# A change to a kernel

A Trainium2 kernel in raw Bass. Each change is traced through the code before it is run; then its result is given, and at the end why.

## The inputs

From the reference program:

~~~python
kernel_name = 'mk_xattn_ffn_d2_seqx_r8_34bc14'
~~~

The reference program's inputs, by name, type and shape:

~~~text
x: float32 [1, 1024, 128]
ctx_1024: float32 [1, 6404, 128]
mask_BxS2_ik0: int32 [1, 6404]
L0_xattn_Wq: float32 [128, 128]
L0_xattn_bq: float32 [128]
L0_xattn_Wk: float32 [128, 128]
L0_xattn_bk: float32 [128]
L0_xattn_Wv: float32 [128, 128]
L0_xattn_bv: float32 [128]
L0_ffn_norm_scale: float32 [128]
L0_ffn_wg: float32 [128, 16]
L0_ffn_bg: float32 [16]
L0_ffn_w1: float32 [16, 128, 256]
L0_ffn_b1: float32 [16, 256]
L0_ffn_w2: float32 [16, 128, 128]
L0_ffn_b2: float32 [16, 128]
L1_xattn_ln_l_w: float32 [128]
L1_xattn_ln_l_b: float32 [128]
L1_xattn_ln_c_w: float32 [128]
L1_xattn_ln_c_b: float32 [128]
L1_xattn_Wq: float32 [128, 1024]
L1_xattn_Wkv: float32 [128, 2048]
L1_xattn_Wo: float32 [1024, 128]
L1_xattn_bo: float32 [128]
L1_ffn_Wg: float32 [128, 8]
L1_ffn_We: float32 [8, 128, 128]
~~~

## The kernel

This version passes the check below. Parts that the changes do not touch are left out, as marked.

~~~python
import math
from contextlib import ExitStack
import concourse.bass as bass
from concourse import mybir
F32 = mybir.dt.float32
F16 = mybir.dt.float16
BF16 = mybir.dt.bfloat16
I32 = mybir.dt.int32
ALU = mybir.AluOpType
ACT = mybir.ActivationFunctionType
AX = mybir.AxisListType
P = 128
SQ = 1024
QT = SQ // P
SK = 6404
KT = -(-SK // P)
KC = -(-SK // 512)
KT4 = 4 * KC
KPAD = KT4 * P
LAST = SK - (KT - 1) * P
D = 128
H = 16
W0 = 8
QUADS = H // 4
D1 = 64
VW = 2 * D1 + 1
# ... lines 27 to 33 left out
EPS = 1e-5
LIMIT = 7.0
ALPHA = 1.702
MASKED = -10000.0
NO_KEY = -30000.0
CLIP = 11.0
SA = 16.0
SW = 256.0
SCORE = SA * SA
MASK_ROW = 24
MAX_ROW = 25
EXP_HI = math.exp(CLIP + SHIFT1)
EXP_LO = math.exp(-CLIP + SHIFT1)
WINDOW = 4
SPREAD = -MASKED - 200.0
ENTRY_SPREAD = 0.98 * SPREAD / 2 * SCORE / W0
C_ID = 0
C_ROWSEL = C_ID + P
C_NLOW_K = C_ROWSEL + 4
C_NLOW_Q = C_NLOW_K + 1
C_ADD_K = C_NLOW_Q + 1
C_ADD_Q = C_ADD_K + 1
C_MASKROW = C_ADD_Q + 1
C_TRI = C_MASKROW
C_LN = C_TRI + E0 * E0
C_VROW = C_LN + 4
C_N = C_VROW + 1
EW = 3 * P + 2
EWBUF = 4
ARENA = 39984
W1_AT = 18240
PROJ = 3 * KC + 2
AHEAD = 3
def build(nc, x, ctx, ctx_t, mask, consts, mask_sel, w0, b0, bv0, norm_scale, wg0, bg0, ew0, b2,
          ln1, w1, wo, bo, wg1, we1, out):
    with ExitStack() as stack:
        def sb(name, shape, dt):
            return stack.enter_context(nc.sbuf_tensor(name, shape, dt))
        def psum(name, shape, dt):
            return stack.enter_context(nc.psum_tensor(name, shape, dt))
        def sem(name):
            return stack.enter_context(nc.semaphore(name))
        cst = sb("cst", [P, C_N], F32)
        cn_hi = sb("cn_hi", [P, KPAD], F16)
        cn_lo = sb("cn_lo", [P, KPAD], F16)
        probs = sb("probs", [P, 2, SQ], F32)
        xres = sb("xres", [P, QT, D], F32)
        xhat = sb("xhat", [P, QT, D], F32)
        small = sb("small", [P, 1792], F32)
        arena = sb("arena", [P, ARENA], F32)
        class Region:
            def __init__(self, of, at=0):
                self.of, self.at = of, at
            def take(self, n, dt=F32):
                words = n if dt in (F32, I32) else -(-n // 2)
                v = self.of[:, self.at:self.at + words]
                self.at += words
                return v if dt == F32 else v.bitcast(dt)
        r = Region(arena)
        cT_hi = r.take(KPAD, F16)
        cT_lo = r.take(KPAD, F16)
        v0_at = r.at
        v0 = r.take(KT4 * H * (VW0 + 1), F16).rearrange("p (t h w) -> p t h w", h=H, w=VW0 + 1)
        w0_hi = r.take(2 * 512 + D, F16)
        w0_lo = r.take(2 * 512 + D, F16)
        xT_hi = r.take(SQ, F16)
        xT_lo = r.take(SQ, F16)
        msel = r.take(KC * P, F16)[0:KC, :]
        mask_rows = r.take(512, F16)[0:KC, :]
        qz_at = r.at
        qz = r.take(H * SQ, F16).rearrange("p (h n) -> p h n", h=H)
        ks_at = r.at
        ks = r.take(QUADS * KPAD, F16).rearrange("p (g n) -> p g n", g=QUADS)
        assert r.at <= ARENA
        r = Region(arena, ks_at)
        c_raw = r.take(KT4 * D).rearrange("p (t d) -> p t d", d=D)
        cT = r.take(KPAD)
        r = Region(arena, qz_at)
        xb = r.take(2 * 512).rearrange("p (b n) -> p b n", b=2)
        yf = r.take(2 * 512).rearrange("p (b n) -> p b n", b=2)
        cbn = r.take(KT4 * 6).rearrange("p (t s) -> p t s", s=6)
        r = Region(arena, v0_at)
        mask_i = r.take(512, I32)[0:KC, :]
        msel_f = r.take(KC * P)[0:KC, :]
        r = Region(arena)
        probs0 = [probs[:, 0, :], probs[:, 1, :], r.take(SQ), r.take(SQ)]
        plow0 = [r.take(SQ, F16), r.take(SQ, F16)]
        w0f = probs[:, :, :].rearrange("p b n -> p (b n)")[:, 0:2 * 512 + D]
        kf = probs[:, :, :].rearrange("p b (c n) -> p (b c) n", n=512)
        qtmp = xhat[:, 0:4, :].rearrange("p t d -> p (t d)").bitcast(F16)
        mp = probs[:, :, :].rearrange("p b n -> p (b n)")[:, 0:KC * H * QT].rearrange(
            "p (c h q) -> p c h q", h=H, q=QT)
        maxsel = xhat[:, :, :].rearrange("p (b t) d -> p b t d", b=2)
        h0 = xhat
        r = Region(arena)
        fT = r.take(SQ)
        ewb = r.take(EWBUF * EW).rearrange("p (b n) -> p b n", b=EWBUF)
        fab = r.take(7 * SQ)
        fa, fb, fsig = ([fab[:, (2 * i + j) * SQ:(2 * i + j + 1) * SQ] for j in range(2)] for i in range(3))
        fs = fab[:, 6 * SQ:7 * SQ]
        xn = r.take(QT * D).rearrange("p (t d) -> p t d", d=D)
        gT = r.take(SQ)[0:E0, :]
        b2s = r.take(D)[0:E0, :]
        nscale = r.take(D)
        wg0s = r.take(E0)
        bg0s = r.take(E0)
        bos = r.take(D)
        assert r.at <= W1_AT
        r = Region(arena, W1_AT)
        w1_hi = r.take(2 * H * P + H * D1, F16)
        w1_lo = r.take(2 * H * P + H * D1, F16)
        w1f_at = r.at
        w1f = r.take(2 * H * P + H * D1)
        r = Region(arena, w1f_at)
        wos = r.take(8 * D).rearrange("p (c n) -> p c n", c=8)
        we1s = r.take(E1 * D)
        xT1 = r.take(SQ)
        bo1 = r.take(D)
        wg1s = r.take(E1)
        r = Region(arena, w1f_at + 2 * H * P + H * D1)
        lat_hi = r.take(SQ, F16)
        lat_lo = r.take(SQ, F16)
        q1_hi = r.take(2 * SQ, F16).rearrange("p (b n) -> p b n", b=2)
        q1_lo = r.take(2 * SQ, F16).rearrange("p (b n) -> p b n", b=2)
        v1b = r.take(KT4 * (VW + 1), F16).rearrange("p (t w) -> p t w", w=VW + 1)
        probs1 = [probs[:, 0, :], probs[:, 1, :], r.take(SQ), r.take(SQ)]
        proj_f = r.take(4 * 256).rearrange("p (b n) -> p b n", b=4)
        acc_f = r.take(QT * VW).rearrange("p (q w) -> p q w", w=VW)
        acc_s = r.take(QT * D1).rearrange("p (q w) -> p q w", w=D1)
        assert r.at <= ARENA, r.at
        plow1 = [xhat[:, 4 * b:4 * b + 4, :].rearrange("p t d -> p (t d)").bitcast(F16) for b in range(2)]
        r = Region(arena)
        k1 = r.take(2 * KPAD, F16).rearrange("p (b n) -> p b n", b=2)
        v1a = r.take(KT4 * (VW + 1), F16).rearrange("p (t w) -> p t w", w=VW + 1)
        o1 = r.take(QT * H * D1).rearrange("p (t n) -> p t n", t=QT)
        assert r.at <= W1_AT, r.at
        v1 = [v1a, v1b]
        oT = arena[:, 0:8 * SQ].rearrange("p (c n) -> p c n", c=8)
        wk1_hi, wk1_lo = (w[:, 0:H * P].rearrange("p (h n) -> p h n", h=H) for w in (w1_hi, w1_lo))
        wq1_hi, wq1_lo = (w[:, H * P:2 * H * P].rearrange("p (h n) -> p h n", h=H) for w in (w1_hi, w1_lo))
# ... lines 174 to 187 left out
        mx = r.take(H * QT)
# ... lines 189 to 210 left out
        def rowsel(j):
            return cst[:, C_ROWSEL + j:C_ROWSEL + j + 1]
        S = psum("S", [P, 2, SQ], F32)
        A = psum("A", [P, 4, 512], F32)
        S4 = S[:, :, :].rearrange("p b (c n) -> p (b c) n", n=512)
        T4 = A[:, :, :]
        M4 = [S4[:, 0:2, :], S4[:, 2:4, :], T4[:, 0:2, :], T4[:, 2:4, :]]
        ld_cst = sem("ld_cst")
        ld_x = sem("ld_x")
# ... lines 220 to 245 left out
        k0_f = sem("k0_f")
        k0_hi = sem("k0_hi")
        k0_done = sem("k0_done")
        v0_psum = sem("v0_psum")
        v0_done = sem("v0_done")
        v0_hi = sem("v0_hi")
        v0_ones = sem("v0_ones")
        q0_psum = sem("q0_psum")
        q0_f = sem("q0_f")
        q0_done = sem("q0_done")
        bounds_ready = sem("bounds_ready")
        boundsT_ready = sem("boundsT_ready")
        window_ready = sem("window_ready")
        mx_psum = sem("mx_psum")
        mx_read = sem("mx_read")
        maxsel_ready = sem("maxsel_ready")
        maxT_ready = sem("maxT_ready")
        maxT_read = sem("maxT_read")
        scores_ready = [sem("scores_ready0"), sem("scores_ready1")]
        exp_done = [sem("exp_done0"), sem("exp_done1")]
        clipped = sem("clipped")
        low_ready = [sem("low_ready0"), sem("low_ready1")]
        pv_done = [sem("pv_done0"), sem("pv_done1")]
        acc_zero = sem("acc_zero")
        acc_read = sem("acc_read")
        acc_copied = sem("acc_copied")
        acc_rec = sem("acc_rec")
        acc_summed = sem("acc_summed")
        head_done = sem("head_done")
        v1_last = sem("v1_last")
        w1_split = sem("w1_split")
# ... lines 277 to 307 left out
        PIECE = KPAD // 4
        block = stack.enter_context(nc.Block())
        @block.sync
        def _(sp):
# ... lines 312 to 318 left out
            for dst, src in ((b2s, b2), (nscale, norm_scale), (wg0s, wg0), (bg0s, bg0)):
                sp.dma_start(dst, src).then_inc(ld_ffn0, 16)
            for b in range(EWBUF):
                sp.dma_start(ewb[:, b, :], ew0[b, :, :]).then_inc(ld_ew[b], 16)
# ... lines 323 to 329 left out
            for dst, src in ((wos, wo), (we1s, we1), (bo1, bo), (wg1s, wg1)):
                sp.dma_start(dst, src).then_inc(ld_end, 16)
            sp.wait_ge(out_ready, 1)
            sp.dma_start(out.rearrange("(t p) d -> p t d", p=P), xres[:, :, :]).then_inc(stored, 16)
# ... lines 334 to 337 left out
            def step(ins):
                steps[0] += 1
                ins.then_inc(pool_step, 1)
                pool.wait_ge(pool_step, steps[0])
            nc.gpsimd.memset(c_raw[:, KT - 1:KT4, :], 0.0).then_inc(raw_zeroed, 1)
            pool.sem_inc(cn_done, 2)
            def cn_low(c, b):
                n = bass.ds(512 * c, 512)
                pool.wait_ge(yf_ready, c + 3)
                pool.wait_ge(cn_done, c + 2)
                nc.gpsimd.tensor_tensor(cn_lo[:, n], yf[:, b, :], cn_hi[:, n], ALU.subtract).then_inc(cn_done, 1)
# ... lines 349 to 359 left out
            def low(n, o, f, h):
                pool.wait_ge(proj_done, n + 3)
                pool.wait_ge(proj_read, n + 2)
                nc.gpsimd.tensor_tensor(o, f, h, ALU.subtract).then_inc(proj_done, 1)
# ... lines 364 to 420 left out
        def act_sqrt(act, n, std, var):
            act.wait_ge(var_ready, n)
            nc.scalar.activation(std, var, ACT.Sqrt).then_inc(std_ready, 1)
        @block.scalar
        def _(act):
            for dst, src, s in ((w0f, w0, ld_w0), (b0s, b0, ld_b0), (bvs, bv0, ld_b0),
                                (mask_i, mask, ld_mask), (msel_f, mask_sel, ld_mask), (cT, ctx_t, ld_ctx_t)):
                act.dma_start(dst, src).then_inc(s, 16)
            act_sqrt(act, 1, xstd, xvar)
            act.wait_ge(hatT_ready, 1)
            nc.scalar.activation(xT_hi, S[:, 0, :], ACT.Copy, scale=SA).then_inc(hatT_copied, 1)
            act.wait_ge(ld_ctx_t, 16)
            for i in range(4):
                nc.scalar.activation(cT_hi[:, i * PIECE:(i + 1) * PIECE], cT[:, i * PIECE:(i + 1) * PIECE],
                                     ACT.Copy, scale=SA).then_inc(cT_hi_ready, 1)
            act_sqrt(act, 2, cstd, cvar)
            act.sem_inc(yf_ready, 2)
            def scaled(c, b):
                act.wait_ge(tr_done, c + 3)
                act.wait_ge(cn_done, c + 1)
                nc.scalar.activation(cn_hi[:, bass.ds(512 * c, 512)], S4[:, b, :], ACT.Identity, bias=ln1c[:, 3:4],
                                     scale=ln1c[:, 2:3])
                nc.scalar.activation(yf[:, b, :], S4[:, b, :], ACT.Identity, bias=ln1c[:, 3:4],
                                     scale=ln1c[:, 2:3]).then_inc(yf_ready, 1)
            with act.Fori(0, KC // 2) as i:
                for b in range(2):
                    scaled(2 * i + b, b)
            scaled(KC - 1, 0)
            for g in range(QUADS):
                act.wait_ge(q0_psum, g + 1)
                if g >= 2:
                    act.wait_ge(q0_done, g - 1)
                nc.scalar.activation(probs[:, g % 2, :], S[:, g % 2, :], ACT.Identity, bias=qkcol[:, g:g + 1],
                                     scale=SA / (SA * SW * math.sqrt(W0))).then_inc(q0_f, 1)
            act.sem_inc(k0_f, 4)
            act.sem_inc(exp_done[0], 2)
            def attention0(C0, NC):
                with act.Fori(0, NC) as c:
                    for g in range(QUADS):
                        act.wait_ge(k0_psum, 4 * c + g + 1)
                        act.wait_ge(k0_done, 4 * c + g + 1)
                        nc.scalar.activation(kf[:, g, :], S4[:, g, :], ACT.Identity, bias=qkcol[:, QUADS + g:QUADS + g + 1],
                                             scale=1.0 / SW).then_inc(k0_f, 1)
                    for u in range(4):
                        act.wait_ge(v0_psum, 4 * c + u + 1)
                        nc.scalar.activation(v0[:, 4 * (C0 + c) + u, :, W0:2 * W0],
                                             T4[:, u, 0:D].rearrange("p (h w) -> p h w", w=W0),
                                             ACT.Copy, scale=1.0 / SW).then_inc(v0_hi, 1)
                nc.scalar.preload_act_table(ACT.Exp)
                act.wait_ge(mx_read, 4 * NC * H + 4)
                act.wait_ge(maxT_read, 8)
                with act.Fori(0, NC * H) as n:
                    for u in range(4):
                        g = 4 * n + u
                        act.wait_ge(scores_ready[0], g + 1)
                        act.wait_ge(pv_done[0], g + 1)
                        nc.scalar.activation(probs0[u], S[:, u % 2, :], ACT.Exp, scale=1.0 / SCORE)\
                            .then_inc(exp_done[0], 1)
            act.wait_ge(q0_done, QUADS)
            act.wait_ge(window_ready, 1)
            with act.If(act.value_load(window[0:1, :], min_val=0, max_val=1) > 0):
                attention0(KC - WINDOW, WINDOW)
            with act.Else():
                attention0(0, KC)
            act_sqrt(act, 3, xstd, xvar)
# ... lines 486 to 493 left out
            with act.Fori(0, E0 // EWBUF) as i:
                for b in range(EWBUF):
# ... lines 496 to 503 left out
                    act.wait_ge(a_ready, e + 1)
                    nc.scalar.activation(fsig[b % 2], fa[b % 2], ACT.Sigmoid, scale=ALPHA).then_inc(sig_ready, 1)
            act_sqrt(act, 5, xstd, xvar)
            act_sqrt(act, 6, xstd, xvar)
            act.wait_ge(hatT_ready, 3)
            nc.scalar.activation(probs[:, 0, :], S[:, 0, :], ACT.Identity, bias=ln1c[:, 1:2],
                                 scale=ln1c[:, 0:1]).then_inc(latf_ready, 1)
            nc.scalar.preload_act_table(ACT.Exp)
            def evacuate(n, out_hi, scale, width, at, bank, rows=P):
                act.wait_ge(proj_psum, n + 1)
                src = T4[0:rows, bank, 0:width]
                f = proj_f[0:rows, :, :].rearrange("p b n -> p (b n)")[:, at:at + width]
                nc.scalar.activation(out_hi, src if len(out_hi.shape) == 2 else src.rearrange(
                    "p (t w) -> p t w", w=D1), ACT.Copy, scale=scale).then_inc(proj_hi, 1)
                nc.scalar.activation(f, src, ACT.Copy, scale=scale).then_inc(proj_read, 1)
            def k1_slot(n, c, half, b, bank):
                act.wait_ge(proj_done, n + 3 - half)
                evacuate(n, k1[:, b, bass.ds(512 * c + 256 * half, 256)], 1.0 / SW, 256, 256 * half,
                         bank)
            def v1_slot(n, c, b, last, bank):
# ... lines 524 to 531 left out
                nc.scalar.activation(o[0:LAST, 4 * c + 2, D1:2 * D1], T4[0:LAST, bank, 2 * D1:3 * D1], ACT.Copy,
                                     scale=1.0 / SW).then_inc(proj_hi, 1)
                nc.scalar.activation(proj_f[:, 2, 0:3 * D1], T4[:, bank, 0:3 * D1], ACT.Copy,
                                     scale=1.0 / SW).then_inc(proj_read, 1)
            def q1_slot(n, half, b, bank):
                act.wait_ge(proj_done, n + 3)
                evacuate(n, q1_hi[:, b, half * 512:half * 512 + 512], 1.0 / SW, 512, 0, bank)
            def slots1(h, b, c, u, first=None, last=False, early=False):
                n = h * PROJ + 3 * c + (2 if first is None else first)
                bank = 3 - u if early else 3
                if u < 2:
                    k1_slot(n + u, c, u, b, bank)
                elif u == 2:
                    v1_slot(n + 2, c, b, last, bank)
                elif first is not None:
                    q1_slot(n + 3, first, b, bank)
            def exp1(g, u):
                act.wait_ge(scores_ready[1], g + 1)
                act.wait_ge(pv_done[1], g + 1)
                nc.scalar.activation(probs1[u % 4], S[:, u % 2, :], ACT.Exp, bias=shift1,
                                     scale=1.0 / (SCORE * math.sqrt(D1))).then_inc(exp_done[1], 1)
            def copy_sums(h):
                act.wait_ge(pv_done[1], (h + 1) * KT4 + 4)
                act.wait_ge(head_done, h + 1)
                for k in range(3):
                    q = slice(3 * k, min(3 * k + 3, QT))
                    w = (q.stop - q.start) * VW
                    last = nc.scalar.copy(acc_f[:, q, :], T4[:, k, 0:w].rearrange("p (q w) -> p q w", w=VW))
                last.then_inc(acc_copied, 1)
            def head1(h, hb, first_head=False, last_head=False):
                def chunk(c, first=None, last=False):
                    for u in range(4):
                        if first == 0 and u == 0 and not first_head:
                            copy_sums(h - 1)
                        if not last_head:
                            slots1(h + 1, 1 - hb, c, u, first, last)
                        if not (last and last_head and u >= 4 - AHEAD):
                            exp1(h * KT4 + 4 * c + u + AHEAD, u + AHEAD)
# ... lines 570 to 603 left out
        def _(pe):
            def transposes(n, src, dst):
                pe.wait_ge(hat_ready, n)
                for t in range(QT):
                    last = nc.tensor.transpose(dst[:, t * P:(t + 1) * P], src[:, t, :], ident)
                last.then_inc(hatT_ready, 1)
            def split_product(o, l_hi, l_lo, r_hi, r_lo, **kw):
                nc.tensor.matmul(o, l_hi, r_hi, start=True, stop=False, **kw)
                nc.tensor.matmul(o, l_lo, r_hi, start=False, stop=False, **kw)
                return nc.tensor.matmul(o, l_hi, r_lo, start=False, stop=True, **kw)
# ... lines 614 to 617 left out
            def ctx_transposes(c, b):
                pe.wait_ge(xb_ready, c + 1)
                pe.wait_ge(yf_ready, c + 1)
                for u in range(4):
                    last = nc.tensor.transpose(S4[:, b, u * P:(u + 1) * P], xb[:, b, u * P:(u + 1) * P], ident)
                last.then_inc(tr_done, 1)
# ... lines 624 to 639 left out
            def hi(p, q):
                return p[:, q * P:(q + 1) * P].bitcast(BF16)[:, 1::2]
# ... lines 642 to 645 left out
            def attention0(C0, NC):
                pe.wait_ge(cT_hi_ready, 5)
                with pe.Fori(0, NC) as c:
                    for g in range(QUADS):
                        pe.wait_ge(k0_f, 4 * c + g + 1)
                        chunk = bass.ds(512 * (C0 + c), 512)
                        w = slice(512 + g * P, 512 + (g + 1) * P)
                        nc.tensor.matmul(S4[:, g, :], w0_hi[:, w], cT_hi[:, chunk], start=True, stop=False)
                        nc.tensor.matmul(S4[:, g, :], w0_lo[:, w], cT_hi[:, chunk], start=False, stop=False)
                        nc.tensor.matmul(S4[:, g, :], w0_hi[:, w], cT_lo[:, chunk], start=False, stop=False)
                        nc.tensor.matmul(S4[:, g, :], msel[:, bass.ds(P * (C0 + c), P)], mask_rows, start=False,
                                         stop=True).then_inc(k0_psum, 1)
                    for u in range(4):
                        pe.wait_ge(v0_done, 4 * c + u + 1)
                        tile = bass.ds(512 * (C0 + c) + u * P, P)
                        nc.tensor.matmul(T4[:, u, 0:D], cT_hi[:, tile], w0_hi[:, 1024:1024 + D], start=True, stop=False)
                        nc.tensor.matmul(T4[:, u, 0:D], cT_hi[:, tile], w0_lo[:, 1024:1024 + D], start=False, stop=False)
                        nc.tensor.matmul(T4[:, u, 0:D], cT_lo[:, tile], w0_hi[:, 1024:1024 + D], start=False,
                                         stop=True).then_inc(v0_psum, 1)
                pe.wait_ge(k0_done, 4 * NC + 4)
                with pe.Fori(0, H) as h:
                    with pe.Fori(0, NC) as c:
                        for k in range(4):
                            pe.wait_ge(mx_read, (h * NC + c) * 4 + k + 1)
                            for m in range(2):
                                last = nc.tensor.matmul(M4[k][:, m, :], qz[:, h, (2 * k + m) * P:(2 * k + m + 1) * P],
                                                        ks[:, h // 4, bass.ds(512 * (C0 + c), 512)], start=True, stop=True)
                            last.then_inc(mx_psum, 1)
                for n in range(8):
                    pe.wait_ge(maxsel_ready, n + 1)
                    if n >= 4:
                        pe.wait_ge(maxT_read, n - 3)
                    for u in range(4):
                        last = nc.tensor.transpose(S4[:, n % 4, u * P:(u + 1) * P], maxsel[:, n % 2, u, :], ident)
                    last.then_inc(maxT_ready, 1)
                def scores0(g, u, quad, h, t):
                    pe.wait_ge(exp_done[0], g + 1)
                    for half in range(2):
                        last = nc.tensor.matmul(S[:, u % 2, half * 512:half * 512 + 512], ks[:, quad, bass.ds(P * t, P)],
                                                qz[:, h, half * 512:half * 512 + 512], start=True, stop=True)
                    last.then_inc(scores_ready[0], 1)
                def pv0(g, u, h, t, a):
                    pe.wait_ge(low_ready[0], g + 1)
                    for q in range(QT):
                        o = T4[:, a, q * VW0:(q + 1) * VW0]
                        nc.tensor.matmul(o, hi(probs0[u], q), v0[:, t, h, 0:VW0], start=False, stop=False,
                                         skip_group_check=True)
                        last = nc.tensor.matmul(o[:, W0:VW0], plow0[u % 2][:, q * P:(q + 1) * P], v0[:, t, h, W0:VW0],
                                                start=False, stop=False, skip_group_check=True)
                    last.then_inc(pv_done[0], 1)
                pe.sem_inc(pv_done[0], 4)
                pe.wait_ge(maxT_read, 8)
                pe.wait_ge(v0_done, 4 * NC + 4)
                pe.wait_ge(v0_ones, 1)
                for u in range(AHEAD):
                    scores0(u, u, 0, 0, 4 * C0 + u)
                def quad0(quad, last_quad):
                    for j in range(4):
                        h = quad * 4 + j
                        def chunk(c, last):
                            for u in range(4):
                                g = 4 * (h * NC + c) + u
                                t = 4 * (C0 + c) + u
                                if not last or u < 4 - AHEAD:
                                    scores0(g + AHEAD, u + AHEAD, quad, h, t + AHEAD)
                                elif j < 3 or not last_quad:
                                    scores0(g + AHEAD, u + AHEAD, quad + (j == 3), h + 1, 4 * C0 + u + AHEAD - 4)
                                if not last and u == 0:
                                    pe.wait_ge(acc_zero, h + 1)
                                pv0(g, u, h, t, j % 2)
                        with pe.Fori(0, NC - 1) as c:
                            chunk(c, False)
                        chunk(NC - 1, True)
                with pe.Fori(0, QUADS - 1) as quad:
                    quad0(quad, False)
# ... lines 721 to 742 left out
            def expert_h(e, b, i):
                pe.wait_ge(ld_ew[b], 16 * i + 16)
                pe.wait_ge(h_read, e + 1)
                for ab in range(2):
                    for half in range(2):
                        n = slice(half * 512, half * 512 + 512)
                        last = nc.tensor.matmul(S[:, ab, n], ewb[:, b, ab * P:(ab + 1) * P], fT[:, n],
                                                start=True, stop=True)
                last.then_inc(h_ready, 1)
            def expert_y(e, b):
                pe.wait_ge(s_ready, e + 3)
                pe.wait_ge(y_added, e + 1)
                for t in range(QT):
                    last = nc.tensor.matmul(T4[:, t // 4, (t % 4) * P:(t % 4 + 1) * P], fs[:, t * P:(t + 1) * P],
                                            ewb[:, b, 2 * P:3 * P], start=True, stop=True)
                last.then_inc(y_ready, 1)
# ... lines 759 to 773 left out
            def free_bank(n, u, early):
                if not early:
                    pe.wait_ge(proj_read, n + 1)
                elif isinstance(n, int) and n < 3:
                    pe.wait_ge(proj_read, 1)
                else:
                    pe.wait_ge(proj_read, n - 1)
                return T4[:, 3 - u if early else 3, :]
            def k1_slot(h, n, c, half, early):
                bank = free_bank(n, half, early)
                k = bass.ds(512 * c + 256 * half, 256)
                split_product(bank[:, 0:256], wk1_hi[:, h, :], wk1_lo[:, h, :], cn_hi[:, k], cn_lo[:, k])\
                    .then_inc(proj_psum, 1)
            def v1_slot(h, n, c, last, early):
                bank = free_bank(n, 2, early)
                for u in range(3 if last else 4):
                    t = bass.ds(512 * c + P * u, P)
                    o = bank[:, u * D1:(u + 1) * D1]
                    nc.tensor.matmul(o, cn_hi[:, t], wv1_hi[:, h, :], start=(u == 0), stop=False, skip_group_check=True)
                    nc.tensor.matmul(o, cn_hi[:, t], wv1_lo[:, h, :], start=False, stop=False, skip_group_check=True)
                    end = nc.tensor.matmul(o, cn_lo[:, t], wv1_hi[:, h, :], start=False, stop=True,
                                           skip_group_check=True)
                end.then_inc(proj_psum, 1)
            def q1_slot(h, n, half, early):
                bank = free_bank(n, 3, early)
                k = slice(half * 512, half * 512 + 512)
                split_product(bank, wq1_hi[:, h, :], wq1_lo[:, h, :], lat_hi[:, k], lat_lo[:, k])\
                    .then_inc(proj_psum, 1)
            def slots1(h, c, u, first=None, last=False, early=False):
                n = h * PROJ + 3 * c + (2 if first is None else first)
                if u < 2:
                    k1_slot(h, n + u, c, u, early)
                elif u == 2:
                    v1_slot(h, n + 2, c, last, early)
                elif first is not None:
                    q1_slot(h, n + 3, first, early)
            def scores1(g, u, hb, t):
                pe.wait_ge(exp_done[1], g + 1)
                for half in range(2):
                    n = slice(half * 512, half * 512 + 512)
                    k = k1[:, hb, bass.ds(P * t, P)]
                    nc.tensor.matmul(S[:, u % 2, n], k, q1_hi[:, hb, n], start=True, stop=False)
                    last = nc.tensor.matmul(S[:, u % 2, n], k, q1_lo[:, hb, n], start=False, stop=True)
                last.then_inc(scores_ready[1], 1)
            def pv1(g, u, hb, t, first):
                pe.wait_ge(low_ready[1], g + 1)
                for q in range(QT):
                    at = (q % 3) * VW
                    o = T4[:, q // 3, at:at + VW]
                    nc.tensor.matmul(o, hi(probs1[u], q), v1[hb][:, t, 0:VW], start=(first and q % 3 == 0),
                                     stop=False, skip_group_check=True)
                    last = nc.tensor.matmul(o[:, D1:VW], plow1[u % 2][:, q * P:(q + 1) * P], v1[hb][:, t, D1:VW],
                                            start=False, stop=False, skip_group_check=True)
                last.then_inc(pv_done[1], 1)
# ... lines 828 to 895 left out
        def _(dve):
            steps = [0]
            norms = [0]
            def step(ins):
                steps[0] += 1
                ins.then_inc(dve_step, 1)
                dve.wait_ge(dve_step, steps[0])
            def finish_stats(st, tmp, mean, var):
                step(nc.vector.tensor_tensor(mean, st[:, :, 1], st[:, :, 4], ALU.add))
                step(nc.vector.tensor_tensor(tmp, st[:, :, 1], st[:, :, 4], ALU.subtract))
                step(nc.vector.tensor_scalar(mean, mean, 0.5, None, ALU.mult))
                step(nc.vector.tensor_scalar(tmp, tmp, 0.5, None, ALU.mult))
                step(nc.vector.tensor_tensor(tmp, tmp, tmp, ALU.mult))
                step(nc.vector.tensor_tensor(var, st[:, :, 2], st[:, :, 5], ALU.add))
                step(nc.vector.tensor_scalar(var, var, 1.0 / D, EPS, ALU.mult, ALU.add))
                return nc.vector.tensor_tensor(var, var, tmp, ALU.add)
            def row_stats(src):
                for t in range(QT):
                    last = nc.vector.bn_stats(bst[:, t, :], src[:, t, :])
                step(last)
            def rsqrt_var(ins, std, out_rstd):
                norms[0] += 1
                ins.then_inc(var_ready, 1)
                dve.wait_ge(std_ready, norms[0])
                step(nc.vector.reciprocal(out_rstd, std))
            def layer_norm(src, dst, ready=None):
                row_stats(src)
                rsqrt_var(finish_stats(bst, stat[:, 0:QT], xmean, xvar), xstd, xrstd)
                for t in range(QT):
                    last = nc.vector.tensor_scalar(dst[:, t, :], src[:, t, :], xmean[:, t:t + 1], xrstd[:, t:t + 1],
                                                   ALU.subtract, ALU.mult)
                if ready:
                    last.then_inc(ready, 1)
                else:
                    step(last)
# ... lines 931 to 959 left out
            def normalized(c, b):
                dve.wait_ge(tr_done, c + 1)
                for u in range(4):
                    t = 4 * c + u
                    last = nc.vector.tensor_scalar(xb[:, b, u * P:(u + 1) * P], c_raw[:, t, :], cmean[:, bass.ds(t, 1)],
                                                   crstd[:, bass.ds(t, 1)], ALU.subtract, ALU.mult)
                last.then_inc(xb_ready, 1)
# ... lines 967 to 976 left out
            for g in range(QUADS):
# ... lines 978 to 981 left out
                step(nc.vector.scalar_tensor_tensor(out=qtmp, in0=qtmp, scalar=cst[:, C_NLOW_Q:C_NLOW_Q + 1],
                                                    in1=probs[:, g % 2, :], op0=ALU.mult, op1=ALU.add))
                nc.vector.tensor_reduce(qbound[:, g:g + 1], qtmp, AX.X, ALU.max, apply_absolute_value=True)
                for j in range(4):
                    last = nc.vector.tensor_scalar(qz[:, 4 * g + j, :], qtmp, rowsel(j), None, ALU.mult)
                last.then_inc(q0_done, 1)
            dve.wait_ge(q0_done, QUADS)
            step(nc.vector.tensor_reduce(decide[:, 0:1], qbound, AX.X, ALU.max))
            nc.vector.tensor_scalar(bounds[:, 3:4], decide[:, 0:1], cst[:, C_VROW:C_VROW + 1], None, ALU.mult)\
                .then_inc(bounds_ready, 1)
            dve.wait_ge(boundsT_ready, 1)
            for j, (start, end, op) in enumerate(((0, KC - WINDOW, ALU.max), (KC - WINDOW, KC, ALU.max),
                                                  (P, 2 * P, ALU.add), (2 * P, 3 * P, ALU.max),
                                                  (3 * P, 4 * P, ALU.max))):
                last = nc.vector.tensor_reduce(decide[0:1, j:j + 1], S4[0:1, 0, start:end], AX.X, op)
            step(last)
            before, inside, weighted, bias, query, key, x_ok, y_ok = (decide[0:1, j:j + 1] for j in range(8))
# ... lines 999 to 1005 left out
            def attention0(C0, NC):
                dve.wait_ge(cT_hi_ready, 4)
                n = slice(512 * C0, 512 * (C0 + NC))
                nc.vector.scalar_tensor_tensor(out=cT_lo[:, n], in0=cT[:, n], scalar=SA, in1=cT_hi[:, n],
                                               op0=ALU.mult, op1=ALU.subtract).then_inc(cT_hi_ready, 1)
                dve.wait_ge(cT_hi_ready, 5)
                with dve.Fori(0, NC) as c:
                    n = bass.ds(512 * (C0 + c), 512)
                    for g in range(QUADS):
                        dve.wait_ge(k0_f, 4 * c + g + 5)
                        nc.vector.tensor_copy(ks[:, g, n], kf[:, g, :]).then_inc(k0_hi, 1)
                    for g in range(QUADS):
                        dve.wait_ge(k0_hi, 4 * c + g + 1)
                        nc.vector.scalar_tensor_tensor(out=ks[:, g, n], in0=ks[:, g, n], scalar=cst[:, C_NLOW_K:C_NLOW_K + 1],
                                                       in1=kf[:, g, :], op0=ALU.mult, op1=ALU.add).then_inc(k0_done, 1)
                    for u in range(4):
                        v = v0[:, 4 * (C0 + c) + u, :, :]
                        dve.wait_ge(v0_hi, 4 * c + u + 1)
                        nc.vector.scalar_tensor_tensor(out=v[:, :, 0:W0], in0=T4[:, u, 0:D].rearrange("p (h w) -> p h w", w=W0),
                                                       scalar=1.0 / SW, in1=v[:, :, W0:2 * W0], op0=ALU.mult,
                                                       op1=ALU.subtract).then_inc(v0_done, 1)
                dve.wait_ge(k0_done, 4 * NC + 4)
                step(nc.vector.memset(probs[:, :, :], -3.0e38))
                dve.sem_inc(mx_read, 4)
                with dve.Fori(0, H) as h:
                    with dve.Fori(0, NC) as c:
                        for k in range(4):
                            dve.wait_ge(mx_psum, (h * NC + c) * 4 + k + 1)
                            nc.vector.tensor_reduce(mp[:, c, h, 2 * k:2 * k + 2], M4[k], AX.X, ALU.max)\
                                .then_inc(mx_read, 1)
                dve.wait_ge(mx_read, 4 * NC * H + 4)
                step(nc.vector.tensor_reduce(mx, mp.rearrange("p c h q -> p (h q) c"), AX.X, ALU.max))
                step(nc.vector.memset(maxsel, 0.0))
                for n in range(8):
                    g, half = n // 2, n % 2
                    if n >= 2:
                        dve.wait_ge(maxT_ready, n - 1)
                    m = mx[:, 4 * g * QT:4 * (g + 1) * QT].rearrange("p (j q) -> p q j", j=4)[:, 4 * half:4 * half + 4, :]
                    nc.vector.tensor_scalar(maxsel[:, n % 2, :, MAX_ROW::32], m, -1.0 / SCORE, SHIFT0, ALU.mult, ALU.add)\
                        .then_inc(maxsel_ready, 1)
                    dve.wait_ge(maxT_ready, n + 1)
                    for j in range(4):
                        o = qz[:, 4 * g + j, half * 512:half * 512 + 512]
                        last = nc.vector.scalar_tensor_tensor(out=o, in0=S4[:, n % 4, :], scalar=rowsel(j), in1=o,
                                                              op0=ALU.mult, op1=ALU.add)
                    last.then_inc(maxT_read, 1)
                for a in range(2):
                    nc.vector.memset(T4[:, a, 0:QT * VW0], 0.0).then_inc(acc_zero, 1)
                def low0(g, u):
                    dve.wait_ge(exp_done[0], g + 3)
                    dve.wait_ge(pv_done[0], g + 3)
                    nc.vector.tensor_tensor(plow0[u % 2], probs0[u], probs0[u].bitcast(BF16)[:, 1::2], ALU.subtract)\
                        .then_inc(low_ready[0], 1)
                def lows0(h, c):
                    for u in range(4):
                        low0(4 * (h * NC + c) + u, u)
                def output0(h, a):
                    acc = T4[:, a, 0:QT * VW0].rearrange("p (q w) -> p q w", w=VW0)
                    o = h0[:, :, bass.ds(W0 * h, W0)]
                    dve.wait_ge(pv_done[0], (h + 1) * (4 * NC) + 4)
                    dve.wait_ge(acc_read, 5 * h + 1)
                    nc.vector.tensor_scalar(rec, acc[:, :, 2 * W0], SA, None, ALU.mult).then_inc(acc_read, 1)
# ... lines 1068 to 1074 left out
                def head0(h, a, last_head=False):
                    with dve.Fori(1, NC) as c:
                        lows0(h, c)
                    if not last_head:
                        lows0(h + 1, 0)
                    output0(h, a)
                dve.sem_inc(acc_read, 1)
                lows0(0, 0)
                with dve.Fori(0, H // 2 - 1) as pair:
# ... lines 1084 to 1146 left out
            def expert_clips(e, b):
                dve.wait_ge(a_raw, e + 1)
                nc.vector.tensor_scalar(fa[b], fa[b], LIMIT, None, ALU.min).then_inc(a_ready, 1)
                dve.wait_ge(h_read, e + 2)
                nc.vector.tensor_scalar(fb[b], fb[b], LIMIT, -LIMIT, ALU.min, ALU.max).then_inc(b_ready, 1)
            def expert_s(e, b):
                dve.wait_ge(sig_ready, e + 1)
                nc.vector.tensor_tensor(fsig[b], fsig[b], fa[b], ALU.mult).then_inc(glu_done, 1)
                dve.wait_ge(glu_done, e + 3)
                dve.wait_ge(b_ready, e + 1)
                nc.vector.scalar_tensor_tensor(out=fs, in0=fb[b], scalar=1.0, in1=fsig[b], op0=ALU.add, op1=ALU.mult)\
                    .then_inc(s_ready, 1)
            def expert_add(e):
                dve.wait_ge(y_ready, e + 1)
                for t in range(QT):
                    last = nc.vector.scalar_tensor_tensor(out=xres[:, t, :], in0=y8[:, t, :],
                                                          scalar=gate[:, t, bass.ds(e, 1)], in1=xres[:, t, :],
                                                          op0=ALU.mult, op1=ALU.add)
                last.then_inc(y_added, 1)
# ... lines 1166 to 1190 left out
            step(nc.vector.tensor_copy(lat_hi, probs[:, 0, :]))
            nc.vector.tensor_tensor(lat_lo, probs[:, 0, :], lat_hi, ALU.subtract).then_inc(hatT_copied, 2)
            dve.sem_inc(proj_read, 1)
            dve.sem_inc(head_done, 1)
            def clip(g, u):
                dve.wait_ge(exp_done[1], g + 3)
                nc.vector.tensor_scalar(probs1[u % 4], probs1[u % 4], EXP_HI, EXP_LO, ALU.min, ALU.max)\
                    .then_inc(clipped, 1)
            def low1(g, u):
                dve.wait_ge(clipped, g + 1)
                dve.wait_ge(pv_done[1], g + 3)
                nc.vector.tensor_tensor(plow1[u % 2], probs1[u], probs1[u].bitcast(BF16)[:, 1::2], ALU.subtract)\
                    .then_inc(low_ready[1], 1)
            def head1(h, first_head=False, last_head=False):
                def chunk(c, last=False):
                    for u in range(4):
                        g = h * KT4 + 4 * c + u
                        if not (last and last_head and u == 3):
                            clip(g + 1, u + 1)
                        low1(g, u)
# ... lines 1211 to 1216 left out
            def reciprocals(h):
                dve.wait_ge(acc_copied, h + 1)
                nc.vector.tensor_scalar(rec, acc_f[:, :, 2 * D1], SA, None, ALU.mult).then_inc(acc_rec, 1)
                dve.wait_ge(acc_rec, 2 * h + 1)
                nc.vector.reciprocal(rec, rec).then_inc(acc_rec, 1)
# ... lines 1222 to 1260 left out
def kernel(**inputs):
# ... lines 1262 to 1266 left out
    def rows0(w):
        t = np.zeros((D, H, 4, W0), f32)
        t[:, :, 0:3, :] = w.T.reshape(D, H, 1, W0)
        return t.reshape(D, H * 32)
    def col0(b):
        t = np.zeros((H, 4, W0), f32)
        t[:, 0:3, :] = b.reshape(H, 1, W0)
        return t.reshape(QUADS, P).T
    def twice(w):
        t = np.zeros((D, H, 2, D1), f32)
        t[...] = w.reshape(D, H, 1, D1)
        return t.reshape(D, H * 2 * D1)
    def bcast(v):
        return np.broadcast_to(v, (P, v.shape[-1]))
# ... lines 1281 to 1329 left out
    args = {k: nc.dram_tensor(f"in_{k}", v.shape, mybir.dt.from_np(v.dtype), kind="ExternalInput").ap()
            for k, v in arrays.items()}
    out = nc.dram_tensor("out_x", (SQ, D), F32, kind="ExternalOutput").ap()
# ... lines 1333 to 1336 left out
~~~

## The check

Each version is built for the chip and then run in the instruction-level simulator with its race detector on. The run must end, and the outputs must be finite and agree with the reference within bounds. A version can fail by a data race, a semaphore race, a deadlock, NaN or inf, wrong values, a read of memory that it has not written, or a refusal by the build. The simulator fills memory that was never written with NaN and refuses most reads of bytes that still belong to an earlier tile. The race detector takes semaphore waits and drains, with what follows from them, as order. Queue order serves between TensorE's matmuls and transposes, except in the row-tile case below; on another engine it does not order a compute instruction's write after an earlier compute instruction's read, whatever the distance. It also counts as data races, when nothing orders them, two engines on one PSUM bank and 32-partition quadrant, reads included; two matmuls from different row tiles of one tiling mode into one bank and quadrant; and two Pool instructions in which different Q7 cores both read or both write the same 16 partitions, the cores being counted from each operand's start partition. A wait on an engine's compute instruction covers its earlier compute instructions. Most reads of SBUF or PSUM bytes last written under another tensor's name are refused, padding included.

## Change 1, to the kernel above

~~~diff
--- before.py
+++ after.py
@@ -60,6 +60,7 @@
 C_N = C_VROW + 1
 EW = 3 * P + 2
 EWBUF = 4
+COPIED = 3
 ARENA = 39984
 W1_AT = 18240
 PROJ = 3 * KC + 2
@@ -121,8 +122,11 @@
         w0f = probs[:, :, :].rearrange("p b n -> p (b n)")[:, 0:2 * 512 + D]
         kf = probs[:, :, :].rearrange("p b (c n) -> p (b c) n", n=512)
         qtmp = xhat[:, 0:4, :].rearrange("p t d -> p (t d)").bitcast(F16)
-        mp = probs[:, :, :].rearrange("p b n -> p (b n)")[:, 0:KC * H * QT].rearrange(
-            "p (c h q) -> p c h q", h=H, q=QT)
+        mp = probs[:, :, :].rearrange("p b n -> p (b n)")[:, 0:KC * H * 2].rearrange(
+            "p (c h q) -> p c h q", h=H, q=2)
+        r = Region(arena)
+        mstage = r.take(COPIED * SQ, F16).rearrange("p (k n) -> p k n", k=COPIED)
+        mtop = [r.take(COPIED * SQ, F16).rearrange("p (k n) -> p k n", k=COPIED) for _ in range(2)]
         maxsel = xhat[:, :, :].rearrange("p (b t) d -> p b t d", b=2)
         h0 = xhat
         r = Region(arena)
@@ -258,6 +262,9 @@
         window_ready = sem("window_ready")
         mx_psum = sem("mx_psum")
         mx_read = sem("mx_read")
+        mx_copied = sem("mx_copied")
+        mx_folded = sem("mx_folded")
+        mx_top = sem("mx_top")
         maxsel_ready = sem("maxsel_ready")
         maxT_ready = sem("maxT_ready")
         maxT_read = sem("maxT_read")
@@ -467,7 +474,21 @@
                                              T4[:, u, 0:D].rearrange("p (h w) -> p h w", w=W0),
                                              ACT.Copy, scale=1.0 / SW).then_inc(v0_hi, 1)
                 nc.scalar.preload_act_table(ACT.Exp)
-                act.wait_ge(mx_read, 4 * NC * H + 4)
+                act.sem_inc(mx_copied, COPIED)
+                def copied(h, c, k, dst):
+                    act.wait_ge(mx_psum, (h * NC + c) * 4 + k + 1)
+                    nc.scalar.activation(dst[:, k, :], M4[k].rearrange("p m n -> p (m n)"), ACT.Copy,
+                                         scale=1.0 / SCORE).then_inc(mx_copied, 1)
+                with act.Fori(0, H // 2) as pair:
+                    for a in range(2):
+                        h = 2 * pair + a
+                        act.wait_ge(mx_top, 2 * h + 2)
+                        for k in range(COPIED):
+                            copied(h, 0, k, mtop[a])
+                        with act.Fori(1, NC) as c:
+                            for k in range(COPIED):
+                                act.wait_ge(mx_folded, (h * (NC - 1) + c - 1) * COPIED + k + 1)
+                                copied(h, c, k, mstage)
                 act.wait_ge(maxT_read, 8)
                 with act.Fori(0, NC * H) as n:
                     for u in range(4):
@@ -663,10 +684,14 @@
                         nc.tensor.matmul(T4[:, u, 0:D], cT_lo[:, tile], w0_hi[:, 1024:1024 + D], start=False,
                                          stop=True).then_inc(v0_psum, 1)
                 pe.wait_ge(k0_done, 4 * NC + 4)
+                pe.wait_ge(v0_done, 4 * NC + 4)
                 with pe.Fori(0, H) as h:
                     with pe.Fori(0, NC) as c:
                         for k in range(4):
-                            pe.wait_ge(mx_read, (h * NC + c) * 4 + k + 1)
+                            if k < COPIED:
+                                pe.wait_ge(mx_copied, (h * NC + c) * COPIED + k + 1)
+                            else:
+                                pe.wait_ge(mx_read, h * NC + c + 1)
                             for m in range(2):
                                 last = nc.tensor.matmul(M4[k][:, m, :], qz[:, h, (2 * k + m) * P:(2 * k + m + 1) * P],
                                                         ks[:, h // 4, bass.ds(512 * (C0 + c), 512)], start=True, stop=True)
@@ -695,7 +720,6 @@
                     last.then_inc(pv_done[0], 1)
                 pe.sem_inc(pv_done[0], 4)
                 pe.wait_ge(maxT_read, 8)
-                pe.wait_ge(v0_done, 4 * NC + 4)
                 pe.wait_ge(v0_ones, 1)
                 for u in range(AHEAD):
                     scores0(u, u, 0, 0, 4 * C0 + u)
@@ -1026,15 +1050,36 @@
                                                        op1=ALU.subtract).then_inc(v0_done, 1)
                 dve.wait_ge(k0_done, 4 * NC + 4)
                 step(nc.vector.memset(probs[:, :, :], -3.0e38))
-                dve.sem_inc(mx_read, 4)
-                with dve.Fori(0, H) as h:
-                    with dve.Fori(0, NC) as c:
-                        for k in range(4):
-                            dve.wait_ge(mx_psum, (h * NC + c) * 4 + k + 1)
-                            nc.vector.tensor_reduce(mp[:, c, h, 2 * k:2 * k + 2], M4[k], AX.X, ALU.max)\
-                                .then_inc(mx_read, 1)
-                dve.wait_ge(mx_read, 4 * NC * H + 4)
-                step(nc.vector.tensor_reduce(mx, mp.rearrange("p c h q -> p (h q) c"), AX.X, ALU.max))
+                dve.sem_inc(mx_read, 1)
+                dve.sem_inc(mx_folded, COPIED)
+                dve.sem_inc(mx_top, 4)
+                mxh = mx.rearrange("p (h q) -> p h q", q=QT)
+                def direct(h, c):
+                    dve.wait_ge(mx_psum, (h * NC + c) * 4 + COPIED + 1)
+                    nc.vector.tensor_reduce(mp[:, c, h, :], M4[COPIED], AX.X, ALU.max).then_inc(mx_read, 1)
+                with dve.Fori(0, H // 2) as pair:
+                    for a in range(2):
+                        h = 2 * pair + a
+                        direct(h, 0)
+                        with dve.Fori(1, NC) as c:
+                            for k in range(COPIED):
+                                n = (h * (NC - 1) + c - 1) * COPIED + k
+                                dve.wait_ge(mx_copied, (h * NC + c) * COPIED + k + COPIED + 1)
+                                dve.wait_ge(mx_folded, n + 1)
+                                nc.vector.tensor_tensor(mtop[a][:, k, :], mtop[a][:, k, :], mstage[:, k, :], ALU.max)\
+                                    .then_inc(mx_folded, 1)
+                            direct(h, c)
+                        dve.wait_ge(mx_folded, (h + 1) * (NC - 1) * COPIED + COPIED)
+                        top = mtop[a].rearrange("p k (m n) -> p (k m) n", n=512)
+                        nc.vector.tensor_tensor(top[:, :, 0:256], top[:, :, 0:256], top[:, :, 256:512], ALU.max)\
+                            .then_inc(mx_top, 1)
+                        dve.wait_ge(mx_top, 2 * h + 5)
+                        nc.vector.tensor_reduce(mxh[:, h, 0:2 * COPIED], top[:, :, 0:256], AX.X, ALU.max)\
+                            .then_inc(mx_top, 1)
+                dve.wait_ge(mx_read, NC * H + 1)
+                dve.wait_ge(mx_top, 2 * H + 4)
+                nc.vector.tensor_scalar(mxh[:, :, 0:2 * COPIED], mxh[:, :, 0:2 * COPIED], SCORE, None, ALU.mult)
+                step(nc.vector.tensor_reduce(mxh[:, :, 2 * COPIED:], mp.rearrange("p c h q -> p h q c"), AX.X, ALU.max))
                 step(nc.vector.memset(maxsel, 0.0))
                 for n in range(8):
                     g, half = n // 2, n % 2
~~~

### Trace

1. The diff, hunk by hunk.
- `COPIED = 3`: new constant.
- `mp` shrinks to `[c, h, 2]` in `probs`. New fp16 views `mstage` and `mtop[0..1]` lie at arena word 0.
- New semaphores: `mx_copied`, `mx_folded`, `mx_top`.
- ScalarE: its `mx_read` wait goes. It now copies `M4[0..2]` (S banks 0-3, A banks 0-1) to fp16 with scale 1/SCORE.
- TensorE: the `v0_done` wait moves ahead of the max loop. k<3 waits on `mx_copied`, and k=3 on `mx_read`.
- VectorE: reduces only `M4[3]` directly, folds the staged copies by max, halves them, reduces into `mxh`, and rescales by SCORE.

2. Sizes. KT=51, KC=13, KT4=52, KPAD=6656, QT=8, H=16. `mp` takes 13·16·2=416 of the 2048 words of `probs`. Each staging view is 3·1024 fp16 = 1536 words: `mstage` at 0-1536, `mtop[0]` at 1536-3072, `mtop[1]` at 3072-4608. `cT_hi` is 0-3328 and `cT_lo` 3328-6656, so `v0` (from 6656), `qz` and `ks` are untouched. No SBUF is added.

3. Is `cT_hi` or `cT_lo` still being read when ScalarE overwrites it? The first `copied` waits `mx_psum` ≥ 1. TensorE increments that after all its k0 and v0 matmuls, and a wait on it covers them. VectorE's read of `cT_hi` and write of `cT_lo` precede `cT_hi_ready` 5, which TensorE waited for. ScalarE's own older `cT_hi` writes are ordered through the same chain. Closed.

4. Are the PSUM banks free at the first max matmul? `mx_copied` starts at 3 through `act.sem_inc(mx_copied, COPIED)`, so it protects nothing for the first trip. S banks: `k0_done` ≥ 4NC+4 means VectorE consumed every `kf`, hence ScalarE finished reading S4. A banks: ScalarE's v0 read precedes `v0_hi`, which VectorE awaits before its own read and `v0_done`. The moved `pe.wait_ge(v0_done, 4 * NC + 4)` covers both. That line is what closes this one.

5. Reuse of M4 by TensorE. Copy number i=(h·NC+c)·3+k leaves `mx_copied` at i+4. The matmul at (h,c,k) waits (h·NC+c)·3+k+1, which is copy i−3, the same k of the preceding chunk. With NC=13, at h=0,c=1,k=0 the wait is 4, exactly copy 0 done. At h=15,c=12,k=2 it is 207·3+3=624, copy 620, correct. For k=3, `mx_read` starts at 1; (0,1) waits 2, after `direct(0,0)`; (15,12) waits 208, after 207 directs. ScalarE and VectorE read disjoint banks (A0-1 against A2-3), so no bank collision arises between them.

6. Staging buffer. Fold n=(h(NC−1)+c−1)·3+k leaves `mx_folded` at n+4. ScalarE writes `mstage[k]` after `mx_folded` ≥ n+1, meaning fold n−3 has finished, the last reader of that slot. At h=0,c=1,k=0 it waits 1 against the initial 3. At h=1,c=1,k=0, NC=13, n=36: wait 37, fold 33, which is head 0, c=12, k=0. VectorE waits `mx_copied` ≥ i+4 (copy finished) and `mx_folded` ≥ n+1, which orders its read of `mtop[a][:, k]` after its own former write. The copy wait also covers the earlier chunk-0 copy. Both directions are ordered.

7. `mtop` double buffering. `mx_top` starts at 4, gaining two per head. ScalarE at head h waits 2h+2: heads 0 and 1 pass at once with 2 and 4; head 2 waits 6, which is head 0's reduction. Head 15 waits 32, head 13's reduction: 4+28=32. VectorE waits `mx_folded` ≥ (h+1)(NC−1)·3+3 before halving (head 0: 39 = 36 folds + 3), then `mx_top` ≥ 2h+5 before reducing, i.e. the halving is complete. The in-place halving is elementwise on identical addresses.

8. Can the engines deadlock? `direct(h,0)` needs TensorE's k=3 at (h,0), which needs copies of (h−1,NC−1) and the last direct of head h−1. Those copies need folds at (h−1,NC−2), which VectorE has passed. Folding (h,c,k) needs copy (h,c,k), which needs fold (h,c−1,k) and its matmul; that matmul needs copy (h,c−1,k) and, through queue order, `direct(h,c−2)`. Every dependency points backwards. ScalarE entering head h needs head h−2 only, while VectorE finishing h−1 needs nothing of h. No cycle exists. NC=4 in the window branch gives the same shape, with folds 1 to 3.

9. Do the semaphores race? Each of the three has one incrementing engine, whose `sem_inc` comes ahead of its instruction increments. ScalarE, VectorE and TensorE are only waiters otherwise, with cumulative thresholds. The new final wait values are reachable: `mx_read` NC·H+1, `mx_top` 2·16+4=36.

10. Index and scale. `M4[k][:, m, :]` holds query tile 2k+m; `top` splits as (k m), so six maxima go to `mxh[:, h, 0:6]` and `mp` fills 6:8. The first six carry 1/SCORE and are multiplied by SCORE afterwards; `maxsel` then applies −1/SCORE to all eight. Unused chunks of `mp` in the window branch hold −3e38 from the memset. The in-place `tensor_scalar` is awaited by the next `step`, which covers earlier VectorE work; the reduce beside it writes other columns.

11. Is fp16 too coarse? −30000 and −10000 fit its range. Rounding alters only the softmax shift, the same for every key of a query, and the value goes into fp16 `qz` anyway. Numerator and the summed column scale together, so it cancels. Even near −10000 the rounding is at most 4, not a change in the ratio.

12. After the loop. VectorE's waits imply every fold, hence every copy, before `maxsel_ready`, so the transposes into S4 and the `T4` zeroing follow ScalarE's reads. ScalarE's exp into `probs` and arena 0-2048 follows `maxT_read` 8, which comes after all reads of `mp`, `mstage` and `mtop`. The removed `mx_read` wait is thereby subsumed. The printed SP weight loads, such as `ewb`, have their earlier waits left out; `ewb` (words 1024-2568) already overlapped `probs0`, live to the end of attention.

13. Legality. ScalarE reads PSUM and writes fp16 SBUF; VectorE `max` on fp16 SBUF and fp16-to-fp32 reductions use tensors starting in one quadrant. The permuted `mp` has three free dims, within the 4-D layout. Copy runs under the Exp table because, as the Trainium skill states, copy is filler in every set.

14. Forecast. No fault was found. The riskiest access is the first max matmul into A banks behind a pre-incremented `mx_copied`; the relocated `v0_done` wait closes it. The remaining doubt is left-out code and builder details, so a pass is expected.

Verdict before the run: it passes the check (chance of passing: 88 in 100).

### Result

The version passed the check.

## Why change 1 passed

A near version failed with a data race:

~~~text
PsumBankConflict: PSUM bank conflict (core 0): PE WRITE(A) and the earlier Activation READ(A) both use PSUM bank 4, partitions 0-31, and nothing orders them: the earlier instruction is Activation instruction #72 and engine PE is only synchronized with Activation instructions through #71.
Prior Instruction I-997 : ACT Activation out=[dt.float16@arena_set:R[Activation_tmp_995][[79968, 128], [18, 16], [1, 8]]] in=[dt.float32@A_set:[[2048, 128], [1, 128]], 0, 0.00390625, 0] func=ActivationFunctionType.Copy  update:S[v0_hi]++1
[cut]
~~~

From that version to this one:

~~~diff
--- before.py
+++ after.py
@@ -685,4 +685,5 @@
                                          stop=True).then_inc(v0_psum, 1)
                 pe.wait_ge(k0_done, 4 * NC + 4)
+                pe.wait_ge(v0_done, 4 * NC + 4)
                 with pe.Fori(0, H) as h:
                     with pe.Fori(0, NC) as c:
@@ -720,5 +721,4 @@
                 pe.sem_inc(pv_done[0], 4)
                 pe.wait_ge(maxT_read, 8)
-                pe.wait_ge(v0_done, 4 * NC + 4)
                 pe.wait_ge(v0_ones, 1)
                 for u in range(AHEAD):
~~~

The place most easily broken is the first max matmul into `M4[2]`, the A tensor's first two banks. The old kernel gated every k on `mx_read`. VectorE opened that with `dve.sem_inc(mx_read, 4)`, after its `v0_hi` waits and the stepped memset, so ScalarE's v0 reads of `T4` were done.

Now k<3 waits on `mx_copied`, which `act.sem_inc(mx_copied, COPIED)` opens by itself. A sequencer increment with no covering wait or drain before it does not show that earlier activations completed: the Trainium skill says so of a nop's increment, and the message counts no order from it.

The loop's `pe.wait_ge(v0_done, 4 * c + u + 1)` lags one chunk, judging by the final count of `4 * NC + 4`. The last chunk's v0 reads therefore stay uncovered, and `k0_done` does not cover them either: VectorE makes its last increment before that chunk's `v0_hi` waits.

The near version shows this: PE's write of PSUM bank 4 meets ACT #72, a Copy from A at offset 0 with scale 0.00390625 (1/SW) that increments `v0_hi`, while PE is synchronized only through #71. The two versions differ only in where `pe.wait_ge(v0_done, 4 * NC + 4)` stands. Ahead of the loop it covers VectorE's last v0 instruction, which itself waited through `v0_hi` for ScalarE's last v0 read, and so for #72 before it. The rule on bank conflicts comes from the message and matches the skill's bank × quadrant collision. The chip was not run.

The trace in hindsight. The forecast was right. Step 4 decided it: it saw that the pre-increment "protects nothing for the first trip" and named the moved `v0_done` wait, the very line the near version lacks there. The counts hold on recount: copy 620 leaves `mx_copied` at 624, fold 33 leaves `mx_folded` at 37, and head 13's reduction leaves `mx_top` at 32. The pass settles, for the simulator on the inputs and the `act.If` branch that ran, the deadlock question of step 8 and the fp16 question of step 11, which leaned on a softmax shift whose `SHIFT0` value is not printed. Step 12's remark on the SP loads rested on left-out waits.

To carry over. When a PSUM loop's gate moves to a semaphore that another engine opens with a bare `sem_inc`, list which earlier readers of those banks the old gate covered through its issuer's program order, and find the wait that now covers them before the first write.
